# Ordering of the ScalarE and VectorE reads of the transposed input in PSUM, in a fused attention and ternary-FFN kernel with hand-placed semaphores

A Trainium2 kernel in raw Bass, reviewed for correctness before it was run.

## The reference

~~~python
import numpy as np
import jax
import jax.numpy as jnp
def _softmax(x, axis=-1):
    return jax.nn.softmax(x, axis=axis)
def _gelu(x):
    return jax.nn.gelu(x, approximate=True)
def _silu(x):
    return jax.nn.silu(x)
def _sigmoid(x):
    return jax.nn.sigmoid(x)
def _layernorm(x, axis=-1, eps=1e-05):
    m = jnp.mean(x, axis=axis, keepdims=True)
    v = jnp.var(x, axis=axis, keepdims=True)
    return (x - m) / jnp.sqrt(v + eps)
def _scatter_add(tgt, idx, src, axis=0):
    return tgt.at[idx].add(src)
def _segment_sum(src, seg, n):
    return jax.ops.segment_sum(src, seg, n)
kernel_name = 'mk_prb_d1_jaxref_r8_a59249'
def setup_inputs(seed: int=0):
    np.random.seed(seed)
    _w = jnp.asarray
    def _L0_attn_setup():
        import jax, jax.numpy as jnp
        import numpy as np
        B, S, HID = (2, 256, 128)
        H, DH = (16, 64)
        RAMP = 32
        NEG = -1000000000.0
        def _split_heads(x):
            b, s, _ = x.shape
            return x.reshape(b, s, H, DH).transpose(0, 2, 1, 3)
        key = jax.random.key(seed)
        ks = jax.random.split(key, 6)
        sc = 1.0 / np.sqrt(HID)
        return {'query': jax.random.normal(ks[0], (B, S, HID), dtype=jnp.float32), 'Wq': jax.random.normal(ks[1], (HID, H * DH), dtype=jnp.float32) * sc, 'Wk': jax.random.normal(ks[2], (HID, H * DH), dtype=jnp.float32) * sc, 'Wv': jax.random.normal(ks[3], (HID, H * DH), dtype=jnp.float32) * sc, 'Wo': jax.random.normal(ks[4], (H * DH, HID), dtype=jnp.float32) * sc, 'span_val': jax.random.uniform(ks[5], (1, H, 1, 1), dtype=jnp.float32, minval=0.0, maxval=0.2)}
    _L0_attn_in = _L0_attn_setup()
    def _L0_ffn_setup():
        import jax, jax.numpy as jnp
        import numpy as np
        B, S, D_IN, D_OUT = (16, 512, 128, 128)
        ACT_BITS = 8
        QB = float(2 ** (ACT_BITS - 1) - 1)
        key = jax.random.key(seed)
        k1, k2, k3 = jax.random.split(key, 3)
        x = jax.random.normal(k1, (B, S, D_IN), dtype=jnp.float32)
        ternary_weight = jax.random.randint(k2, (D_OUT, D_IN), 0, 3, dtype=jnp.int32)
        bias = jax.random.normal(k3, (D_OUT,), dtype=jnp.float32)
        act_scale = (jnp.max(jnp.abs(x)) / QB).astype(jnp.float32)
        return {'x': x, 'ternary_weight': ternary_weight, 'bias': bias, 'act_scale': act_scale}
    _L0_ffn_in = _L0_ffn_setup()
    _d = {'L0_attn_query': _L0_attn_in['query'], 'L0_attn_Wq': _L0_attn_in['Wq'], 'L0_attn_Wk': _L0_attn_in['Wk'], 'L0_attn_Wv': _L0_attn_in['Wv'], 'L0_attn_Wo': _L0_attn_in['Wo'], 'L0_attn_span_val': _L0_attn_in['span_val'], 'L0_ffn_ternary_weight': _L0_ffn_in['ternary_weight'], 'L0_ffn_bias': _L0_ffn_in['bias'], 'L0_ffn_act_scale': _L0_ffn_in['act_scale']}
    _x0 = _d['L0_attn_query']
    _d['L0_attn_query'] = jax.random.normal(jax.random.fold_in(jax.random.key(seed), 1), (4, 1024, 128), dtype=_x0.dtype)
    del _x0
    return _d
def reference(L0_attn_query, L0_attn_Wq, L0_attn_Wk, L0_attn_Wv, L0_attn_Wo, L0_attn_span_val, L0_ffn_ternary_weight, L0_ffn_bias, L0_ffn_act_scale):
    def _L0_attn_ref(query, Wq, Wk, Wv, Wo, span_val):
        import jax, jax.numpy as jnp
        import numpy as np
        B, S, HID = (2, 256, 128)
        H, DH = (16, 64)
        RAMP = 32
        NEG = -1000000000.0
        def _split_heads(x):
            b, s, _ = x.shape
            return x.reshape(b, s, H, DH).transpose(0, 2, 1, 3)
        q = _split_heads(query @ Wq)
        k = _split_heads(query @ Wk)
        v = _split_heads(query @ Wv)
        w = jnp.einsum('bhqd,bhkd->bhqk', q, k) / DH
        s = q.shape[2]
        causal = jnp.triu(jnp.full((s, s), NEG, dtype=w.dtype), k=1)
        w = w + causal[None, None]
        w = jax.nn.softmax(w, axis=-1)
        attn_span = jnp.float32(s)
        tmpl = jnp.arange(s, dtype=jnp.float32).reshape(1, 1, 1, s)
        mask = jnp.clip((tmpl + span_val * attn_span) / (RAMP + 1), 0.0, 1.0)
        w = w * mask
        w = w / (jnp.sum(w, axis=-1, keepdims=True) + 1e-08)
        out = jnp.einsum('bhqk,bhkd->bhqd', w, v)
        out = out.transpose(0, 2, 1, 3).reshape(out.shape[0], s, H * DH)
        return out @ Wo
    def _L0_ffn_ref(x, ternary_weight, bias, act_scale):
        import jax, jax.numpy as jnp
        import numpy as np
        B, S, D_IN, D_OUT = (16, 512, 128, 128)
        ACT_BITS = 8
        QB = float(2 ** (ACT_BITS - 1) - 1)
        scale = jnp.maximum(act_scale, 1e-05)
        x_int = jnp.clip(jnp.round(x / scale), -QB, QB)
        x_dq = jnp.nan_to_num(x_int * scale, nan=0.0, posinf=10000.0, neginf=-10000.0)
        w = ternary_weight.astype(jnp.float32) - 1.0
        return jnp.einsum('bsi,oi->bso', x_dq, w) + bias
    x = L0_attn_query
    xn = _layernorm(x, axis=-1)
    x = x + _L0_attn_ref(xn, L0_attn_Wq, L0_attn_Wk, L0_attn_Wv, L0_attn_Wo, L0_attn_span_val) + _L0_ffn_ref(xn, L0_ffn_ternary_weight, L0_ffn_bias, L0_ffn_act_scale)
    return x
_drawn_inputs = setup_inputs
def setup_inputs(seed=0):
    import zlib
    import numpy as np
    out = dict(_drawn_inputs(seed))
    spreads = {}
    factors = {'L0_attn_Wq': 8.0, 'L0_attn_Wk': 8.0, 'L0_attn_span_val': 64.0}
    for name, (base, spread) in spreads.items():
        noise = np.random.default_rng([zlib.crc32(name.encode()), seed]).standard_normal(out[name].shape)
        drawn = base * np.exp(spread * noise) if base else spread * noise
        out[name] = jnp.asarray(drawn.astype(out[name].dtype))
    for name, factor in factors.items():
        out[name] = (out[name] * factor).astype(out[name].dtype)
    return out
~~~

## The kernel before

This version failed with a data race:

~~~text
PsumBankConflict: PSUM bank conflict (core 0): DVE READ(ring) and the earlier Activation READ(ring) both use PSUM bank 0, partitions 0-31, and nothing orders them: the earlier instruction is Activation instruction #9 and engine DVE is only synchronized with Activation instructions through #8. Two engines may not access one 2048-byte PSUM bank within the same 32-partition quadrant at the same time, reads included and whether or not their bytes overlap (here partitions 0-127 on Activation and 0-127 on DVE): the bank is one single-ported RAM per partition and the hardware does not arbitrate. On trn2 the NEFF runs to completion and NRT reports TRAINIUM_NC_ERROR_TYPE_PSUM_COLLISION (NRT_EXEC_COMPLETED_WITH_ERR, code 1004), a colliding read can return corrupted data and a colliding Activation or DVE write is mostly dropped; measured for every pairing of a PE write, an Activation read or write and a DVE read or write in one block, clean across quadrants and across banks. Order the two with a semaphore wait, or put them on different banks. (neuron-cc's scheduler fences such pairs, in a pass concourse does not run; Tile serializes the accesses to each PSUM bank.)
Prior Instruction I-1907 : ACT Activation out=[dt.float32@xf_set:[[1024, 128], [1, 512]]] in=[dt.float32@ring_set:[[3072, 128], [1, 512]], 0, 1, 0] func=ActivationFunctionType.Copy  update:S[xf_done]++1
[cut]
~~~

~~~python
from contextlib import ExitStack
import concourse.bass as bass
from concourse import mybir
ALU = mybir.AluOpType
ACT = mybir.ActivationFunctionType
AX = mybir.AxisListType.X
F32 = mybir.dt.float32
F32R = mybir.dt.float32r
I32 = mybir.dt.int32
U32 = mybir.dt.uint32
P = 128
HALF = 512
RAMP = 32
EPS_LN = 1e-5
EPS_SUM = 1e-8
ACT_QB = 127.0
ROUND = 12582912.0
FLT_MAX = 3.4028234663852886e38
MASKED = -1e30
N_PAIRS = 32
PAIRS_OF_BATCH = 8
PE_PLAN = ("T Q+ K+ G11- M0+ M1+ S0 S1 S2 M2+ D1- M3+ V+ S3 S4 M4+ S5 S6 M5+ Y1- X0 M6+ M7+ S7 D0 G3 "
           "M8+ S8 S9 S10 M9+ Y0 X1 W M10+ M11+ S11 G7")
ACT_PLAN = "Z Qhi+ Khi+ E0 E1 E2 ln1- ex1- E3 E4 E5 E6 X0 E7 ln0 ex0 E8 E9 E10 X1 E11"
DVE_PLAN = ("Tc Z Qlo+ Klo+ R0+ R1+ R2+ R3+ t1- Vs+ u1- R4+ o1- R5+ Ya1- X0 R6+ R7+ t0 u0 R8+ o0 q R9+ "
            "R10+ Ya0 X1 W R11+ Rc+")
POOL_PLAN = "L0 A0 L1 A1 L2 A2 L3 A3 A4 A5 A6 A7 L8 L9 L10 L11 A8 A9 A10 A11 B"
SP_PLAN = "mrow kext+ store-"
TILES = [(0, kb) for kb in range(4)] + [(1, kb) for kb in range(8)]
NT = len(TILES)
MAX_UNITS = ([(j, 0, 128 * (j + 1)) for j in range(4)] + [(j, 0, 512) for j in range(4, 8)]
             + [(j, 512, 128 * (j - 3)) for j in range(4, 8)])
NM = len(MAX_UNITS)
GROUP_OF = {"G3": range(0, 4), "G7": range(4, 8), "G11": range(8, 12)}
STEP_OF = {0: 0, 1: 1, 2: 2, 3: 3, 5: 4, 8: 5, 9: 6}
def happens(name, i):
    if name in ("X0", "X1"):
        return i % PAIRS_OF_BATCH == PAIRS_OF_BATCH - 2 and i < N_PAIRS - PAIRS_OF_BATCH
    if name == "W":
        return i == 1
    if name == "q":
        return i % PAIRS_OF_BATCH < PAIRS_OF_BATCH - 1
    if name == "Z":
        return i in STEP_OF
    if name == "B":
        return i in (5, 7, 9)
    if name == "store":
        return i % PAIRS_OF_BATCH == PAIRS_OF_BATCH - 1
    return True
def walk(plan):
    for i in range(-1, N_PAIRS + 1):
        for word in plan.split():
            name = word.rstrip("+-")
            pair = i + (1 if word[-1] == "+" else -1 if word[-1] == "-" else 0)
            if 0 <= pair < N_PAIRS and happens(name, pair):
                yield name, pair
IN_RING = [("X", -2)] + [u for u in walk(PE_PLAN) if u[0][0] in "QKSMV"]
IN_BESIDE = [u for u in walk(PE_PLAN) if u[0][0] in "TDYXW"]
PLACE = {u: n for n, u in enumerate(IN_RING)}
PLACE_BESIDE = {u: n for n, u in enumerate(IN_BESIDE)}
NSLOT = 3
def batch_of_turn(i):
    return i // PAIRS_OF_BATCH + 1
def first_col(t):
    c, kb = TILES[t]
    return max(0, kb - 4 * c) * P
def is_diag(t):
    c, kb = TILES[t]
    return kb >= 4 * c
DIAG_UPTO = [sum(is_diag(u) for u in range(t + 1)) for t in range(NT)]
NDIAG = DIAG_UPTO[-1]
def attention_ffn(nc, x_dram, wq_dram, wk_dram, wv_dram, wo_dram, span_dram, tern_dram, bias_dram,
                  scale_dram, out_dram):
    B, S, D = x_dram.shape
    H = span_dram.shape[1]
    DH = wq_dram.shape[1] // H
    NPB = H // 2
    KB = S // P
    HB = HALF // P
    NB = B * KB
    assert D == P and DH == 64 and S == 2 * HALF and B * NPB == N_PAIRS and NPB == PAIRS_OF_BATCH
    ctx = ExitStack()
    with ctx:
        def sb(name, shape, dt=F32):
            return ctx.enter_context(nc.sbuf_tensor(name, shape, dt))
        def sem(name):
            return ctx.enter_context(nc.semaphore(name))
        x_sb = sb("x_sb", [P, NB, D])
        xn_sb = sb("xn_sb", [P, NB * P])
        x1 = sb("x1", [P, S], F32R)
        x2 = sb("x2", [P, S], F32R)
        xf = sb("xf", [P, S])
        fq = sb("fq", [P, S])
        w_raw = [sb(f"w_raw{n}", [P, H * DH]) for n in range(2)]
        w1 = [sb(f"w1_{n}", [P, H * DH], F32R) for n in range(2)]
        w2 = [sb(f"w2_{n}", [P, H * DH], F32R) for n in range(2)]
        wv = sb("wv", [P, H * DH])
        wo = sb("wo", [P, NPB, P])
        q1 = [sb(f"q1_{p}", [P, S], F32R) for p in range(2)]
        q2 = [sb(f"q2_{p}", [P, S], F32R) for p in range(2)]
        k1 = [sb(f"k1_{p}", [P, S], F32R) for p in range(2)]
        k2 = [sb(f"k2_{p}", [P, S], F32R) for p in range(2)]
        kext = [sb(f"kext{p}", [P, S], F32R) for p in range(2)]
        mrow = [sb(f"mrow{p}", [P, S], F32R) for p in range(2)]
        lnw = sb("lnw", [H, 2, S], F32R)
        v_sb = [sb(f"v_{p}", [P, KB, 2, DH]) for p in range(2)]
        NPROB = 8
        prob = [sb(f"prob_{n}", [P, 2, HALF]) for n in range(NPROB)]
        psumd = [sb(f"psumd_{c}", [P, 2, HALF]) for c in range(2)]
        lnden = sb("lnden", [P, HALF])
        r0 = [sb(f"r0_{c}", [P, HALF]) for c in range(2)]
        rden = sb("rden", [P, HALF])
        o_sb = [sb(f"o_{c}", [P, HALF]) for c in range(2)]
        rowmax = [sb(f"rowmax{p}", [P, P]) for p in range(2)]
        rowmax2 = [sb(f"rowmax2_{p}", [P, 2, HB]) for p in range(2)]
        maxrow = sb("maxrow", [2 * KB, P], F32R)
        causal = sb("causal", [P, HALF])
        ident = sb("ident", [P, P])
        ones = sb("ones", [P, DH])
        key_no = sb("key_no", [P, KB])
        span_b = sb("span_b", [P, H])
        span16 = sb("span16", [H, 1])
        mask = sb("mask", [P, NPB, KB, 2])
        wrec = sb("wrec", [P, NPB, KB, 2])
        vtab = sb("vtab", [P, NPB, KB, 2])
        tern_i = sb("tern_i", [P, P], I32)
        tern = sb("tern", [P, P])
        ternT = sb("ternT", [P, P])
        bias_b = sb("bias_b", [P, P])
        scale_b = sb("scale_b", [P, 1])
        sc = sb("sc", [P, 8])
        big = sb("big", [P, 2])
        stats = sb("stats", [P, NB, 6])
        mv = sb("mv", [P, NB, 2])
        vpe = sb("vpe", [P, NB])
        lnv = sb("lnv", [P, NB])
        rs0 = sb("rs0", [P, NB])
        rstd = sb("rstd", [P, NB])
        tmp = sb("tmp", [P, NB])
        ring = ctx.enter_context(nc.psum_tensor("ring", [P, NSLOT, 2, HALF], F32))
        beside = ctx.enter_context(nc.psum_tensor("beside", [P, HALF], F32))
        pv = ctx.enter_context(nc.psum_tensor("pv", [P, HALF], F32))
        x_landed = [sem(f"x_landed{b}") for b in range(B)]
        small_landed = sem("small_landed")
        span_landed = sem("span_landed")
        w_first_landed = sem("w_first_landed")
        w_rest_landed = sem("w_rest_landed")
        wv_landed = sem("wv_landed")
        wo_landed = sem("wo_landed")
        consts_done = sem("consts_done")
        pool_step = sem("pool_step")
        w_hi_done = sem("w_hi_done")
        w_lo_done = sem("w_lo_done")
        wgt_done = sem("wgt_done")
        lnw_done = sem("lnw_done")
        lnw_split = sem("lnw_split")
        bias_added = sem("bias_added")
        ext_done = sem("ext_done")
        var_done = sem("var_done")
        lnv_done = sem("lnv_done")
        rs0_done = sem("rs0_done")
        xn_done = sem("xn_done")
        dve_step = sem("dve_step")
        tern_done = sem("tern_done")
        ternT_done = sem("ternT_done")
        fq_step = sem("fq_step")
        turned_ready = sem("turned_ready")
        x1_done = sem("x1_done")
        x2_done = sem("x2_done")
        xf_done = sem("xf_done")
        qk_ready = sem("qk_ready")
        hi_done = sem("hi_done")
        low_done = sem("low_done")
        v_ready = sem("v_ready")
        v_done = sem("v_done")
        max_ready = sem("max_ready")
        max_read = sem("max_read")
        rowmax_done = sem("rowmax_done")
        maxrow_ready = sem("maxrow_ready")
        maxrow_done = sem("maxrow_done")
        mrow_landed = [sem(f"mrow_landed{p}") for p in range(2)]
        kext_landed = [sem(f"kext_landed{p}") for p in range(2)]
        scores_ready = sem("scores_ready")
        exp_done = sem("exp_done")
        sel_done = sem("sel_done")
        acc_done = sem("acc_done")
        pv_done = sem("pv_done")
        den_ready = sem("den_ready")
        lnden_done = sem("lnden_done")
        r0_done = sem("r0_done")
        newton_done = sem("newton_done")
        rden_done = sem("rden_done")
        o_done = sem("o_done")
        y_ready = sem("y_ready")
        y_added = sem("y_added")
        out_stored = sem("out_stored")
        ternT_ready = sem("ternT_ready")
        apart = sem("apart")
        block = ctx.enter_context(nc.Block())
        NCONST = 4
        FQ_STEPS = 7
        def slot(name, i):
            return PLACE[name, i] % NSLOT
        def tiles_upto(i, t):
            return i * NT + t + 1
        def halves_upto(i, c):
            return i * 2 + c + 1
        def wait_apart(engine, sem, value):
            engine.wait_ge(sem, value)
            engine.sem_inc(apart, 1)
        @block.sync
        def _(sp):
            def load_input(b):
                sp.dma_start(x_sb[:, b * KB:(b + 1) * KB, :],
                             x_dram[b, :, :].rearrange("(n p) d -> p n d", p=P)).then_inc(x_landed[b], 16)
            load_input(0)
            for n, w in enumerate((wq_dram, wk_dram)):
                sp.dma_start(w_raw[n][:, 0:P], w[:, 0:P]).then_inc(w_first_landed, 16)
            sp.dma_start(wv[:, :], wv_dram[:, :]).then_inc(wv_landed, 16)
            for n, w in enumerate((wq_dram, wk_dram)):
                sp.dma_start(w_raw[n][:, P:H * DH], w[:, P:H * DH]).then_inc(w_rest_landed, 16)
            for b in range(1, B):
                load_input(b)
            sp.dma_start(wo[:, :, :], wo_dram.rearrange("(n p) d -> p n d", p=P)).then_inc(wo_landed, 16)
            def place_key_weights(i, p):
                if i >= 2:
                    sp.wait_ge(exp_done, tiles_upto(i - 2, NT - 1))
                else:
                    sp.wait_ge(lnw_split, 2)
                    sp.wait_ge(ext_done, 4 * (i + 1))
                for h in range(2):
                    head = (i % NPB) * 2 + h
                    sp.dma_start(kext[p][h * DH + 1:h * DH + 3, :].bitcast(F32),
                                 lnw[head:head + 1, :, :].bitcast(F32)).then_inc(kext_landed[p], 16)
            def place_maxrow(i, p):
                if i >= 2:
                    sp.wait_ge(exp_done, tiles_upto(i - 2, NT - 1))
                sp.wait_ge(maxrow_done, i + 1)
                for h in range(2):
                    sp.dma_start(mrow[p][h * DH:h * DH + 1, :].bitcast(F32),
                                 maxrow[h * KB:(h + 1) * KB, :].bitcast(F32)).then_inc(mrow_landed[p], 16)
            def store(b, n0, n1):
                sp.dma_start(out_dram[b, n0 * P:n1 * P, :].rearrange("(n p) d -> p n d", p=P),
                             x_sb[:, b * KB + n0:b * KB + n1, :]).then_inc(out_stored, 16)
            for name, i in walk(SP_PLAN):
                if name == "mrow":
                    place_maxrow(i, i % 2)
                elif name == "kext":
                    place_key_weights(i, i % 2)
                else:
                    b = i // NPB
                    sp.wait_ge(y_added, halves_upto(i, 0))
                    store(b, 0, HB)
                    sp.wait_ge(y_added, halves_upto(i, 1))
                    store(b, HB, KB)
            sp.wait_ge(out_stored, 16 * 2 * B)
        @block.gpsimd
        def _(pool):
            g = nc.gpsimd
            g.memset(ident[:, :], 0.0).then_inc(pool_step, 1)
            g.memset(causal[:, :], 0.0).then_inc(pool_step, 1)
            g.iota(key_no[:, :], [[P, KB]], base=0, channel_multiplier=1,
                   allow_small_or_imprecise_dtypes=True).then_inc(consts_done, 1)
            pool.wait_ge(pool_step, 2)
            g.affine_select(out=ident[:, :], in_=ident[:, :], compare_op=ALU.not_equal, fill=1.0,
                            base=0, pattern=[[-1, P]], channel_multiplier=1).then_inc(consts_done, 1)
            g.affine_select(out=causal[:, HALF - P:HALF], in_=causal[:, HALF - P:HALF], compare_op=ALU.is_ge,
                            fill=MASKED, base=0, pattern=[[-1, P]], channel_multiplier=1
                            ).then_inc(consts_done, 1)
            g.memset(ones[:, :], 1.0).then_inc(consts_done, 1)
            def split_weights(n, cols, landed, value):
                pool.wait_ge(landed, value)
                g.tensor_scalar(w1[n][:, cols], w_raw[n][:, cols], 1.0, None, ALU.mult).then_inc(w_hi_done, 1)
            def rest_of_weights(n, cols, count):
                pool.wait_ge(w_hi_done, count)
                g.tensor_tensor(w2[n][:, cols], w_raw[n][:, cols], w1[n][:, cols].bitcast(F32), ALU.subtract
                                ).then_inc(w_lo_done, 1)
            for n in range(2):
                split_weights(n, slice(0, P), w_first_landed, 32)
            for n in range(2):
                rest_of_weights(n, slice(0, P), 2)
            wgt = fq[0:H, :]
            g.iota(wgt, [[1, S]], base=0, channel_multiplier=0,
                   allow_small_or_imprecise_dtypes=True).then_inc(pool_step, 1)
            pool.wait_ge(span_landed, 32)
            g.tensor_scalar(span16[:, :], span16[:, :], float(S), None, ALU.mult).then_inc(pool_step, 1)
            pool.wait_ge(pool_step, 4)
            g.tensor_scalar(wgt, wgt, span16[:, 0:1], 1.0 / (RAMP + 1), ALU.add, ALU.mult
                            ).then_inc(pool_step, 1)
            pool.wait_ge(pool_step, 5)
            g.tensor_scalar(wgt, wgt, 0.0, 1.0, ALU.max, ALU.min).then_inc(pool_step, 1)
            pool.wait_ge(pool_step, 6)
            g.tensor_scalar(wgt, wgt, EPS_SUM, None, ALU.add).then_inc(wgt_done, 1)
            pool.wait_ge(lnw_done, 1)
            g.tensor_scalar(wgt, wgt, float(DH), None, ALU.mult).then_inc(pool_step, 1)
            pool.wait_ge(pool_step, 7)
            g.tensor_scalar(lnw[:, 0, :], wgt, 1.0, None, ALU.mult).then_inc(lnw_split, 1)
            pool.wait_ge(lnw_split, 1)
            g.tensor_tensor(lnw[:, 1, :], wgt, lnw[:, 0, :].bitcast(F32), ALU.subtract).then_inc(lnw_split, 1)
            for n in range(2):
                split_weights(n, slice(P, H * DH), w_rest_landed, 32)
            for n in range(2):
                rest_of_weights(n, slice(P, H * DH), 4)
            def add_bias(b):
                pool.wait_ge(small_landed, 48)
                pool.wait_ge(xn_done, KB * (b + 1))
                rows = x_sb[:, b * KB:(b + 1) * KB, :]
                g.tensor_tensor(rows, rows, bias_b[:, :].unsqueeze(1).to_broadcast([P, KB, P]), ALU.add
                                ).then_inc(bias_added, 1)
            add_bias(0)
            def select(i, t):
                lo = first_col(t)
                pool.wait_ge(exp_done, tiles_upto(i, t))
                d = prob[(i * NT + t) % NPROB][:, :, lo:lo + P]
                g.affine_select(out=d, in_=d, compare_op=ALU.is_ge, fill=0.0, base=0,
                                pattern=[[0, 2], [1, P]], channel_multiplier=-1).then_inc(sel_done, 1)
            def add(i, t):
                c, kb = TILES[t]
                lo = first_col(t)
                pr = prob[(i * NT + t) % NPROB]
                before = prob[(i * NT + t - 1) % NPROB]
                acc = psumd[c]
                if c == 1 and kb == 0:
                    return
                if i > 0 and kb == (0 if c == 0 else 1):
                    pool.wait_ge(den_ready, halves_upto(i - 1, c))
                if is_diag(t):
                    pool.wait_ge(sel_done, i * NDIAG + DIAG_UPTO[t])
                else:
                    pool.wait_ge(exp_done, tiles_upto(i, t))
                if kb == 0:
                    g.tensor_scalar(acc[:, :, 0:P], pr[:, :, 0:P], 1.0, None, ALU.mult)
                elif kb == 1:
                    g.tensor_tensor(acc[:, :, lo:HALF], before[:, :, lo:HALF], pr[:, :, lo:HALF], ALU.add
                                    ).then_inc(acc_done, 2)
                else:
                    pool.wait_ge(acc_done, i * NT + t)
                    g.tensor_tensor(acc[:, :, lo:HALF], acc[:, :, lo:HALF], pr[:, :, lo:HALF], ALU.add
                                    ).then_inc(acc_done, 1)
            for name, i in walk(POOL_PLAN):
                if name[0] == "L":
                    select(i, int(name[1:]))
                elif name[0] == "A":
                    add(i, int(name[1:]))
                else:
                    add_bias((5, 7, 9).index(i) + 1)
        @block.scalar
        def _(act):
            a = nc.scalar
            act.dma_start(span_b[:, :], span_dram.rearrange("a h b c -> (a b c) h").to_broadcast([P, H])
                          ).then_inc(span_landed, 16)
            act.dma_start(span16[:, :], span_dram.rearrange("a h b c -> h (a b c)")).then_inc(span_landed, 16)
            for dst, src in ((bias_b[:, :], bias_dram.unsqueeze(0).to_broadcast([P, P])),
                             (scale_b[:, :], scale_dram.to_broadcast([P, 1])),
                             (tern_i[:, :], tern_dram[:, :])):
                act.dma_start(dst, src).then_inc(small_landed, 16)
            a.preload_act_table_set("natural_log_exp_and_others")
            def rstd_start(group, blocks):
                act.wait_ge(var_done, group)
                a.activation(lnv[:, blocks], vpe[:, blocks], ACT.Ln).then_inc(lnv_done, 1)
                act.wait_ge(lnv_done, group)
                a.activation(rs0[:, blocks], lnv[:, blocks], ACT.Exp, scale=-0.5).then_inc(rs0_done, 1)
            def turned(b, c, src):
                cols = slice(c * HALF, (c + 1) * HALF)
                if b > 0 and c == 0:
                    act.wait_ge(v_ready, b * NPB)
                    act.wait_ge(fq_step, (b - 1) * FQ_STEPS + 1)
                act.wait_ge(turned_ready, 2 * b + c + 1)
                a.activation(x1[:, cols], src, ACT.Copy).then_inc(x1_done, 1)
                a.activation(xf[:, cols], src, ACT.Copy).then_inc(xf_done, 1)
            def high_parts(i, p, name):
                s = slot(name, i)
                act.wait_ge(qk_ready, 2 * i + "QK".index(name) + 1)
                dst = (q1 if name == "Q" else k1)[p]
                a.activation(dst[:, :], ring[:, s, :, :].rearrange("p c n -> p (c n)"), ACT.Copy
                             ).then_inc(hi_done, 1)
            def exps(i, t):
                lo = first_col(t)
                n = i * NT + t
                act.wait_ge(scores_ready, tiles_upto(i, t))
                if n >= NPROB:
                    act.wait_ge(pv_done, n - NPROB + 1)
                    act.wait_ge(acc_done, n - NPROB + 1)
                a.activation(prob[n % NPROB][:, :, lo:HALF], ring[:, slot(f"S{t}", i), :, lo:HALF], ACT.Exp,
                             scale=1.0 / DH).then_inc(exp_done, 1)
            def logarithms(i, c):
                act.wait_ge(den_ready, halves_upto(i, c))
                a.activation(lnden[:, :], beside[:, :], ACT.Ln).then_inc(lnden_done, 1)
            def inverses(i, c):
                act.wait_ge(lnden_done, halves_upto(i, c))
                a.activation(r0[c][:, :], lnden[:, :], ACT.Exp, scale=-1.0).then_inc(r0_done, 1)
            rstd_start(1, slice(0, KB))
            for c in range(2):
                turned(0, c, ring[:, slot("X", -2), c, :])
            act.wait_ge(wgt_done, 1)
            a.activation(fq[0:H, :], fq[0:H, :], ACT.Ln).then_inc(lnw_done, 1)
            for name, i in walk(ACT_PLAN):
                if name in ("Qhi", "Khi"):
                    high_parts(i, i % 2, name[0])
                elif name[0] == "E":
                    exps(i, int(name[1:]))
                elif name[:2] == "ln":
                    logarithms(i, int(name[2:]))
                elif name[:2] == "ex":
                    inverses(i, int(name[2:]))
                elif name[0] == "X":
                    turned(batch_of_turn(i), int(name[1:]), beside[:, :])
                elif i == 5:
                    rstd_start(2, slice(KB, NB))
        @block.vector
        def _(dve):
            v = nc.vector
            steps = [0]
            def then(ins):
                steps[0] += 1
                ins.then_inc(dve_step, 1)
                dve.wait_ge(dve_step, steps[0])
            def statistics(b):
                dve.wait_ge(x_landed[b], 16)
                for n in range(b * KB, (b + 1) * KB):
                    last = v.bn_stats(stats[:, n, :], x_sb[:, n, :])
                then(last)
            def variances(n0, n1):
                for n in range(n0, n1):
                    last = v.bn_aggr(mv[:, n, :], stats[:, n, :])
                then(last)
                v.tensor_scalar(vpe[:, n0:n1], mv[:, n0:n1, 1], EPS_LN, None, ALU.add).then_inc(var_done, 1)
            def rstd_finish(group, bl):
                dve.wait_ge(rs0_done, group)
                then(v.tensor_tensor(tmp[:, bl], rs0[:, bl], rs0[:, bl], ALU.mult))
                then(v.tensor_tensor(tmp[:, bl], tmp[:, bl], vpe[:, bl], ALU.mult))
                then(v.tensor_scalar(tmp[:, bl], tmp[:, bl], -0.5, 1.5, ALU.mult, ALU.add))
                then(v.tensor_tensor(rstd[:, bl], rs0[:, bl], tmp[:, bl], ALU.mult))
            def normalise(b):
                for n in range(b * KB, (b + 1) * KB):
                    v.tensor_scalar(xn_sb[:, n * P:(n + 1) * P], x_sb[:, n, :], mv[:, n, 0:1],
                                    rstd[:, n:n + 1], ALU.subtract, ALU.mult).then_inc(xn_done, 1)
            def turned(b, c, src):
                cols = slice(c * HALF, (c + 1) * HALF)
                dve.wait_ge(x1_done, 2 * b + c + 1)
                v.tensor_tensor(x2[:, cols], src, x1[:, cols].bitcast(F32), ALU.subtract).then_inc(x2_done, 1)
            def quantisation_scale():
                dve.wait_ge(small_landed, 48)
                then(v.tensor_scalar(sc[:, 0:1], scale_b[:, :], 1e-5, None, ALU.max))
                v.memset(big[:, 0:1], 1e4)
                v.memset(big[:, 1:2], -1e4)
                v.memset(sc[:, 2:3], 0.0)
                v.memset(sc[:, 3:4], 1.0)
                then(v.tensor_scalar(sc[:, 4:5].bitcast(U32), scale_b[:, :], FLT_MAX, None, ALU.is_le))
                v.copy_predicated(sc[:, 2:3], sc[:, 4:5].bitcast(U32), sc[:, 0:1])
                then(v.copy_predicated(sc[:, 3:4], sc[:, 4:5].bitcast(U32), sc[:, 0:1]))
                then(v.reciprocal(sc[:, 5:6], sc[:, 3:4]))
                v.tensor_scalar(tern[:, :], tern_i[:, :], -1.0, None, ALU.add).then_inc(tern_done, 1)
            def quantise(b, step):
                over = xn_sb[:, b * S:(b + 1) * S].bitcast(U32)
                if b or step > 1:
                    dve.wait_ge(fq_step, b * FQ_STEPS + (step - 1))
                else:
                    dve.wait_ge(lnw_split, 2)
                if step == 1:
                    ins = v.tensor_scalar(fq[:, :], xf[:, :], sc[:, 5:6], ACT_QB, ALU.mult, ALU.min)
                elif step == 2:
                    ins = v.tensor_scalar(fq[:, :], fq[:, :], -ACT_QB, ROUND, ALU.max, ALU.add)
                elif step == 3:
                    ins = v.tensor_scalar(fq[:, :], fq[:, :], -ROUND, sc[:, 2:3], ALU.add, ALU.mult)
                elif step == 4:
                    ins = v.tensor_scalar(over, fq[:, :], FLT_MAX, None, ALU.is_gt)
                elif step == 5:
                    ins = v.copy_predicated(fq[:, :], over, big[:, 0:1].to_broadcast([P, S]))
                elif step == 6:
                    ins = v.tensor_scalar(over, fq[:, :], -FLT_MAX, None, ALU.is_lt)
                else:
                    ins = v.copy_predicated(fq[:, :], over, big[:, 1:2].to_broadcast([P, S]))
                ins.then_inc(fq_step, 1)
            def layer_norm_rest(step):
                if step == 0:
                    quantisation_scale()
                if step < 3:
                    statistics(step + 1)
                if step == 3:
                    variances(KB, NB)
                elif step == 4:
                    rstd_finish(2, slice(KB, NB))
                if step > 3:
                    normalise(step - 3)
            def low_parts(i, p, name):
                s = slot(name, i)
                hi, lo = (q1, q2) if name == "Q" else (k1, k2)
                dve.wait_ge(hi_done, 2 * i + "QK".index(name) + 1)
                v.tensor_tensor(lo[p][:, :], ring[:, s, :, :].rearrange("p c n -> p (c n)"),
                                hi[p][:, :].bitcast(F32), ALU.subtract).then_inc(low_done, 1)
            def weighted_values(i, p):
                s = slot("V", i)
                dve.wait_ge(v_ready, i + 1)
                if i >= 2:
                    dve.wait_ge(pv_done, tiles_upto(i - 2, NT - 1))
                v.tensor_tensor(v_sb[p][:, :, :, :],
                                ring[:, s, :, :].rearrange("p c (k h d) -> p (c k) h d", k=HB, h=2),
                                vtab[:, i % NPB, :, :].unsqueeze(3).to_broadcast([P, KB, 2, DH]),
                                ALU.mult).then_inc(v_done, 1)
            def maxima(i, p, m):
                j, k0, n = MAX_UNITS[m]
                s = slot(f"M{m}", i)
                maxes = rowmax[p][:, 0:2 * KB].rearrange("p (h j) -> p h j", h=2)
                dst = maxes[:, :, j:j + 1] if k0 == 0 else rowmax2[p][:, :, j - HB:j - HB + 1]
                wait_apart(dve, max_ready, i * NM + m + 1)
                if k0 + n == (j + 1) * P:
                    for h in range(2):
                        last = v.tensor_tensor_reduce(
                            out=ring[:, s, h, 0:n], in0=ring[:, s, h, 0:n], in1=causal[:, HALF - n:HALF],
                            scale=1.0, scalar=MASKED, op0=ALU.add, op1=ALU.max, accum_out=dst[:, h, :])
                else:
                    last = v.tensor_reduce(dst[:, :, 0], ring[:, s, :, 0:n], axis=AX, op=ALU.max)
                last.then_inc(max_read, 1)
            def combine_maxima(i, p):
                dve.wait_ge(max_read, (i + 1) * NM)
                late = rowmax[p][:, 0:2 * KB].rearrange("p (h j) -> p h j", h=2)[:, :, HB:KB]
                v.tensor_tensor(late, late, rowmax2[p][:, :, :], ALU.max).then_inc(rowmax_done, 1)
            def maxima_out(i):
                dve.wait_ge(maxrow_ready, i + 1)
                if i > 0:
                    dve.wait_ge(mrow_landed[1 - i % 2], 32 * ((i + 1) // 2))
                v.tensor_copy(maxrow[:, :], beside[0:2 * KB, 0:P]).then_inc(maxrow_done, 1)
            def newton_first(i, c):
                dve.wait_ge(r0_done, halves_upto(i, c))
                v.tensor_tensor(beside[:, :], beside[:, :], r0[c][:, :], ALU.mult).then_inc(newton_done, 1)
            def newton_second(i, c):
                dve.wait_ge(newton_done, halves_upto(i, c))
                v.scalar_tensor_tensor(out=rden[:, :], in0=beside[:, :], scalar=2.0, in1=r0[c][:, :],
                                       op0=ALU.subtract, op1=ALU.mult).then_inc(rden_done, 1)
            def normalise_values(i, c):
                dve.wait_ge(rden_done, halves_upto(i, c))
                dve.wait_ge(pv_done, tiles_upto(i, HB - 1 if c == 0 else NT - 1))
                v.scalar_tensor_tensor(out=o_sb[c][:, :], in0=pv[:, :], scalar=-1.0, in1=rden[:, :],
                                       op0=ALU.mult, op1=ALU.mult).then_inc(o_done, 1)
            def add_output(i, c):
                b = i // NPB
                dve.wait_ge(y_ready, halves_upto(i, c))
                dve.wait_ge(bias_added, b + 1)
                rows = x_sb[:, b * KB + c * HB:b * KB + (c + 1) * HB, :]
                v.tensor_tensor(rows, rows, beside[:, :].rearrange("p (n d) -> p n d", n=HB),
                                ALU.add).then_inc(y_added, 1)
            for p in range(2):
                v.memset(kext[p][:, :].bitcast(F32), 0.0)
                then(v.memset(mrow[p][:, :].bitcast(F32), 0.0))
                for h in range(2):
                    v.memset(kext[p][h * DH:h * DH + 1, :].bitcast(F32), -1.0).then_inc(ext_done, 1)
                    v.memset(mrow[p][h * DH:h * DH + 3, :].bitcast(F32), 1.0).then_inc(ext_done, 1)
                v.memset(rowmax[p][:, :], 0.0)
            statistics(0)
            variances(0, KB)
            rstd_finish(1, slice(0, KB))
            normalise(0)
            dve.wait_ge(consts_done, NCONST)
            dve.wait_ge(span_landed, 32)
            then(v.tensor_scalar(span_b[:, :], span_b[:, :], float(S), None, ALU.mult))
            for h in range(H):
                last = v.tensor_scalar(mask[:, h // 2, :, h % 2], key_no[:, :], span_b[:, h:h + 1],
                                       1.0 / (RAMP + 1), ALU.add, ALU.mult)
            then(last)
            then(v.tensor_scalar(mask[:, :, :, :], mask[:, :, :, :], 0.0, 1.0, ALU.max, ALU.min))
            for c in range(2):
                turned(0, c, ring[:, slot("X", -2), c, :])
            then(v.tensor_scalar(wrec[:, :, :, :], mask[:, :, :, :], EPS_SUM, None, ALU.add))
            then(v.reciprocal(wrec[:, :, :, :], wrec[:, :, :, :]))
            then(v.tensor_tensor(vtab[:, :, :, :], mask[:, :, :, :], wrec[:, :, :, :], ALU.mult))
            for name, i in walk(DVE_PLAN):
                if name in ("Qlo", "Klo"):
                    low_parts(i, i % 2, name[0])
                elif name == "Vs":
                    weighted_values(i, i % 2)
                elif name == "Rc":
                    combine_maxima(i, i % 2)
                elif name[0] == "R":
                    maxima(i, i % 2, int(name[1:]))
                elif name == "Tc":
                    maxima_out(i)
                elif name[0] == "t":
                    newton_first(i, int(name[1:]))
                elif name[0] == "u":
                    newton_second(i, int(name[1:]))
                elif name[0] == "o":
                    normalise_values(i, int(name[1:]))
                elif name[:2] == "Ya":
                    add_output(i, int(name[2:]))
                elif name == "q":
                    quantise(i // NPB, i % NPB + 1)
                elif name[0] == "X":
                    turned(batch_of_turn(i), int(name[1:]), beside[:, :])
                elif name == "Z":
                    layer_norm_rest(STEP_OF[i])
                else:
                    dve.wait_ge(ternT_ready, 1)
                    v.tensor_copy(ternT[:, :], beside[:, 0:P]).then_inc(ternT_done, 1)
        @block.tensor
        def _(pe):
            t_ = nc.tensor
            def slot_left(name, i):
                n = PLACE[name, i]
                if n < NSLOT:
                    return
                unit, j = IN_RING[n - NSLOT]
                if unit[0] == "S":
                    pe.wait_ge(exp_done, tiles_upto(j, int(unit[1:])))
                elif unit[0] == "M":
                    pe.wait_ge(max_read, j * NM + int(unit[1:]) + 1)
                elif unit in "QK":
                    pe.wait_ge(low_done, 2 * j + "QK".index(unit) + 1)
                elif unit == "V":
                    pe.wait_ge(v_done, j + 1)
                else:
                    pe.wait_ge(x2_done, 2)
                    pe.wait_ge(xf_done, 2)
            def beside_left(name, i):
                n = PLACE_BESIDE[name, i]
                if n == 0:
                    return
                unit, j = IN_BESIDE[n - 1]
                if unit == "T":
                    pe.wait_ge(maxrow_done, j + 1)
                elif unit[0] == "D":
                    pe.wait_ge(rden_done, halves_upto(j, int(unit[1:])))
                elif unit[0] == "Y":
                    pe.wait_ge(y_added, halves_upto(j, int(unit[1:])))
                elif unit[0] == "X":
                    pe.wait_ge(x2_done, 2 * batch_of_turn(j) + int(unit[1:]) + 1)
                    pe.wait_ge(xf_done, 2 * batch_of_turn(j) + int(unit[1:]) + 1)
                else:
                    pe.wait_ge(ternT_done, 1)
            def turn(b, c, out):
                pe.wait_ge(xn_done, b * KB + (c + 1) * HB)
                for k in range(HB):
                    n = b * KB + c * HB + k
                    last = t_.transpose(out[:, k * P:(k + 1) * P], xn_sb[:, n * P:(n + 1) * P], ident[:, :])
                last.then_inc(turned_ready, 1)
            def projection(i, name):
                s = slot(name, i)
                n = "QK".index(name)
                cols = slice((i % NPB) * P, (i % NPB + 1) * P)
                if name == "Q":
                    pe.wait_ge(w_lo_done, 2 if i == 0 else 4)
                for c in range(2):
                    if name == "Q":
                        pe.wait_ge(x2_done, 2 * (i // NPB) + c + 1)
                    rows = slice(c * HALF, (c + 1) * HALF)
                    t_.matmul(ring[:, s, c, :], w1[n][:, cols], x1[:, rows], start=True, stop=False)
                    t_.matmul(ring[:, s, c, :], w1[n][:, cols], x2[:, rows], start=False, stop=False)
                    last = t_.matmul(ring[:, s, c, :], w2[n][:, cols], x1[:, rows], start=False, stop=True)
                last.then_inc(qk_ready, 1)
            def values(i):
                s = slot("V", i)
                pe.wait_ge(wv_landed, 16)
                for kb in range(KB):
                    last = t_.matmul(ring[:, s, kb // HB, (kb % HB) * P:(kb % HB + 1) * P],
                                     xf[:, kb * P:(kb + 1) * P], wv[:, (i % NPB) * P:(i % NPB + 1) * P],
                                     start=True, stop=True)
                last.then_inc(v_ready, 1)
            def max_unit(i, p, m):
                j, k0, n = MAX_UNITS[m]
                s = slot(f"M{m}", i)
                if m == 0:
                    pe.wait_ge(hi_done, 2 * i + 2)
                for h in range(2):
                    rows = slice(h * DH, (h + 1) * DH)
                    last = t_.matmul(ring[:, s, h, 0:n], q1[p][rows, j * P:(j + 1) * P],
                                     k1[p][rows, k0:k0 + n], start=True, stop=True)
                last.then_inc(max_ready, 1)
            def turn_maxima(i, p):
                pe.wait_ge(rowmax_done, i + 1)
                t_.transpose(beside[:, 0:P], rowmax[p][:, :], ident[:, :]
                             ).then_inc(maxrow_ready, 1)
            def scores_of(i, p, t):
                c, kb = TILES[t]
                s = slot(f"S{t}", i)
                lo = first_col(t)
                cols = slice(c * HALF + lo, (c + 1) * HALF)
                keys = slice(kb * P, (kb + 1) * P)
                if t == 0:
                    pe.wait_ge(low_done, 2 * i + 2)
                    if i < 2:
                        pe.wait_ge(ext_done, 4 * (i + 1))
                    pe.wait_ge(kext_landed[p], 32 * (i // 2 + 1))
                    pe.wait_ge(mrow_landed[p], 32 * (i // 2 + 1))
                parts = ((k1, q1), (k1, q2), (k2, q1), (kext, mrow))
                for at, (k, q) in enumerate(parts):
                    for h in range(2):
                        rows = slice(h * DH, (h + 1) * DH)
                        last = t_.matmul(ring[:, s, h, lo:HALF], k[p][rows, keys], q[p][rows, cols],
                                         start=(at == 0), stop=(at == len(parts) - 1))
                last.then_inc(scores_ready, 1)
            def value_products(i, p, t):
                c, kb = TILES[t]
                lo = first_col(t)
                if is_diag(t):
                    pe.wait_ge(sel_done, i * NDIAG + DIAG_UPTO[t])
                else:
                    pe.wait_ge(exp_done, tiles_upto(i, t))
                if kb == 0 and (c == 1 or i > 0):
                    pe.wait_ge(o_done, halves_upto(i, 0) if c == 1 else halves_upto(i - 1, 1))
                if t == 0:
                    pe.wait_ge(v_done, i + 1)
                for h in range(2):
                    last = t_.matmul(pv[h * DH:(h + 1) * DH, lo:HALF], v_sb[p][:, kb, h, :],
                                     prob[(i * NT + t) % NPROB][:, h, lo:HALF], start=(kb == 0),
                                     stop=(kb == HB * (c + 1) - 1))
                last.then_inc(pv_done, 1)
            def denominators(i, c):
                pe.wait_ge(acc_done, tiles_upto(i, HB - 1 if c == 0 else NT - 1))
                for h in range(2):
                    last = t_.matmul(beside[h * DH:(h + 1) * DH, :], ones[:, :], psumd[c][:, h, :],
                                     start=True, stop=True)
                last.then_inc(den_ready, 1)
            def output_projection(i, c):
                with_ffn = i % NPB == NPB - 1
                pe.wait_ge(o_done, halves_upto(i, c))
                if i == 0 and c == 0:
                    pe.wait_ge(wo_landed, 16)
                if with_ffn:
                    pe.wait_ge(ternT_done, 1)
                    pe.wait_ge(fq_step, (i // NPB + 1) * FQ_STEPS)
                for k in range(HB):
                    out = beside[:, k * P:(k + 1) * P]
                    last = t_.matmul(out, o_sb[c][:, k * P:(k + 1) * P], wo[:, i % NPB, :], start=True,
                                     stop=not with_ffn)
                    if with_ffn:
                        last = t_.matmul(out, fq[:, c * HALF + k * P:c * HALF + (k + 1) * P], ternT[:, :],
                                         start=False, stop=True)
                last.then_inc(y_ready, 1)
            pe.wait_ge(consts_done, NCONST)
            for c in range(2):
                turn(0, c, ring[:, slot("X", -2), c, :])
            for name, i in walk(PE_PLAN):
                if (name, i) in PLACE:
                    slot_left(name, i)
                elif (name, i) in PLACE_BESIDE:
                    beside_left(name, i)
                if name in GROUP_OF:
                    for t in GROUP_OF[name]:
                        value_products(i, i % 2, t)
                elif name == "T":
                    turn_maxima(i, i % 2)
                elif name in "QK":
                    projection(i, name)
                elif name == "V":
                    values(i)
                elif name[0] == "S":
                    scores_of(i, i % 2, int(name[1:]))
                elif name[0] == "M":
                    max_unit(i, i % 2, int(name[1:]))
                elif name[0] == "D":
                    denominators(i, int(name[1:]))
                elif name[0] == "Y":
                    output_projection(i, int(name[1:]))
                elif name[0] == "X":
                    turn(batch_of_turn(i), int(name[1:]), beside[:, :])
                else:
                    pe.wait_ge(tern_done, 1)
                    t_.transpose(beside[:, 0:P], tern[:, :], ident[:, :]).then_inc(ternT_ready, 1)
_INS = ["L0_attn_query", "L0_attn_Wq", "L0_attn_Wk", "L0_attn_Wv", "L0_attn_Wo", "L0_attn_span_val",
        "L0_ffn_ternary_weight", "L0_ffn_bias", "L0_ffn_act_scale"]
def kernel(**inputs):
    import concourse.bacc as bacc
    import numpy as np
    from concourse.bass_utils import run_bass_kernel_spmd
    nc = bacc.Bacc("TRN2", target_bir_lowering=False, num_devices=1)
    arrays, args = {}, []
    for name in _INS:
        a = np.ascontiguousarray(inputs[name])
        if a.ndim == 0:
            a = a.reshape(1, 1)
        arrays[f"in_{name}"] = a
        args.append(nc.dram_tensor(f"in_{name}", a.shape, mybir.dt.from_np(a.dtype), kind="ExternalInput").ap())
    shape = inputs["L0_attn_query"].shape
    args.append(nc.dram_tensor("out_0", shape, F32, kind="ExternalOutput").ap())
    attention_ffn(nc, *args)
    r = run_bass_kernel_spmd(nc, [arrays], core_ids=[0])
    return r.results[0]["out_0"]
~~~

## The change

Each transposed half of the normalised input sits in one PSUM bank. ScalarE copies it twice, to `x1` and `xf`, and VectorE then subtracts `x1` from it to get `x2`. The change makes VectorE wait for the second copy (`xf_done`) rather than the first, so that the two engines never read the bank together. `x2_done` then stands for all three readers, so TensorE's separate `xf_done` waits are dropped.

~~~diff
--- before.py
+++ after.py
@@ -436,9 +436,9 @@
                     v.tensor_scalar(xn_sb[:, n * P:(n + 1) * P], x_sb[:, n, :], mv[:, n, 0:1],
                                     rstd[:, n:n + 1], ALU.subtract, ALU.mult).then_inc(xn_done, 1)
             def turned(b, c, src):
                 cols = slice(c * HALF, (c + 1) * HALF)
-                dve.wait_ge(x1_done, 2 * b + c + 1)
+                dve.wait_ge(xf_done, 2 * b + c + 1)
                 v.tensor_tensor(x2[:, cols], src, x1[:, cols].bitcast(F32), ALU.subtract).then_inc(x2_done, 1)
             def quantisation_scale():
                 dve.wait_ge(small_landed, 48)
                 then(v.tensor_scalar(sc[:, 0:1], scale_b[:, :], 1e-5, None, ALU.max))
@@ -609,9 +609,8 @@
                 elif unit == "V":
                     pe.wait_ge(v_done, j + 1)
                 else:
                     pe.wait_ge(x2_done, 2)
-                    pe.wait_ge(xf_done, 2)
             def beside_left(name, i):
                 n = PLACE_BESIDE[name, i]
                 if n == 0:
                     return
@@ -623,9 +622,8 @@
                 elif unit[0] == "Y":
                     pe.wait_ge(y_added, halves_upto(j, int(unit[1:])))
                 elif unit[0] == "X":
                     pe.wait_ge(x2_done, 2 * batch_of_turn(j) + int(unit[1:]) + 1)
-                    pe.wait_ge(xf_done, 2 * batch_of_turn(j) + int(unit[1:]) + 1)
                 else:
                     pe.wait_ge(ternT_done, 1)
             def turn(b, c, out):
                 pe.wait_ge(xn_done, b * KB + (c + 1) * HB)
~~~

## The check

The check is the build for the chip, then a run in the instruction-level simulator with its race detector on. The run must end, and the outputs must be finite and agree with the reference within bounds. The ways it can end:

A. it passes
B. a data race: two accesses to the same memory (SBUF, PSUM or DRAM) that nothing orders, a PSUM bank conflict among them
C. a semaphore race: a wait that different increments can meet, or an increment or clear that is not ordered with a wait and can change what the wait sees
D. deadlock or hang: instructions wait on each other for ever, whether the build finds the cycle, the simulator stops, or the run times out
E. NaN or inf turns up in an output or on the way
F. wrong values: finite, but they differ from the reference by more than the check allows
G. a read of memory that was never written or still holds another tile's data, or an access out of bounds
H. the build refuses the kernel: no space, an operand or instruction that the hardware rules do not allow, or a check of the builder such as low-precision accumulation
I. the chip stops the program with an error

## The review, before the run

**The changed ordering.** In ACT's `turned`, the `x1` copy is issued before the `xf` copy, and both read `src`. ScalarE completes in order, so `dve.wait_ge(xf_done, 2 * b + c + 1)` covers both the `x1` data and the end of ACT's reads of the bank. ACT then moves to the other half, which is another bank in the ring case. In the `beside` case PE's next write to the bank is gated by `x2_done`. The Trainium skill's PSUM page counts two reads by different engines on one bank and quadrant as a collision; that pair is now ordered.

**Dropped PE waits.** `x2_done` is incremented after DVE has seen `xf_done`, so PE inherits ACT's progress. `values` reads `xf` only after Q has waited for `x2_done` on both halves. `quantise` step 1 reads `xf` after DVE's own wait. `x1_done` now has no waiter, which is harmless.

**Rewriting `x1`/`x2`/`xf`.** ACT waits `v_ready, b * NPB` and `fq_step, (b - 1) * FQ_STEPS + 1`. V(8b-1) precedes X0 in PE's plan. Safe.

**Other PSUM users.**
- Q and K: DVE waits `hi_done`, PE waits `low_done`.
- S waits `exp_done`, M waits `max_read`, V waits `v_done`.
- D: `newton_first` waits `r0_done`, which follows ACT's Ln read.
- `pv` is released by `o_done`.

No unordered pair found.

**Counts.**
- `acc_done` goes 2, 3, 4, 6, …, 12 per pair. Tiles 0 and 4 are covered by the +2 of the next tile, which also reads them.
- `sel_done` is 8 per pair and `max_ready` 12 per pair.
- DMA semaphores are waited only at full totals, and the next increments are ordered behind the waiters.

**SBUF reuse.** `prob` waits for `pv_done` and `acc_done`. `fq` is rewritten after `Ya1-`, which follows PE's last read. `kext` and `mrow` wait for `exp_done` of pair i-2. Safe.

**Numerics.** The shift by the approximate row maximum cancels in the ratio. The weights `mask + EPS_SUM` with `vtab` reproduce the reference's denominator.

**In-order plans against each other: the least trusted place.** The earlier failure stopped at ACT instruction #9, so nothing of the main loop has been exercised.

PE's plan ends `M9+ Y0 X1 W M10+ M11+ S11 G7`. DVE's ends `R9+ R10+ Ya0 X1 W R11+ Rc+`. In iteration 1, `W` happens:
- The previous user of `beside` is Y0(1), so `beside_left("W", 1)` executes `pe.wait_ge(y_added, halves_upto(1, 0))`, which waits for 3.
- `y_added` stands at 2, from Ya0(0) and Ya1(0). The third increment is Ya0(1).
- Before Ya0(1), DVE must pass R10(2): `wait_apart(dve, max_ready, i * NM + m + 1)` with i=2, m=10, which waits for 35.
- PE has issued max units through M9(2), so `max_ready` is 34. M10(2) comes after W(1) in PE's stream.

PE waits for DVE's Ya0(1), and DVE waits for PE's M10(2). No other instruction increments either semaphore, and both queues are in order. The cycle is certain, whatever the timing. ACT then stalls at E11(1), and Pool and SP stall behind it.

The same cycle would occur at X1 in pairs 6, 14 and 22: PE would wait for `y_added` 13 while DVE waits for `max_ready` 95. Iteration 0 escapes because neither X1 nor W happens there; T(1) waits for Y0(0) only after M10 and M11 have been issued. X0 is safe too, since `Ya1-` precedes `R6+` on DVE just as `Y1- X0` precedes `M6+` on PE.

The diff does not touch the plans, so the cycle remains. An earlier race would have to be in the prologue or in iterations -1 to 1, and the checks above found none.

Chances: A 3%, B 4%, C 1%, D 89%, E 0.5%, F 1%, G 0.5%, H 0.5%, I 0.5%

Forecast: D

## The result

The version deadlocked.

~~~text
DeadlockException: Deadlock detected!
simulate(): machine quiescent with 6 timeline(s) still parked — deadlock:
  core 0 I-2015: parked on SemWait { wait: SyncWait { sync_type: semaphore, id: 145, ant_name: Some("scores_ready"), wait_mode: sem_ge_imm, wait_value: Some(24), wait_reg: None }, receive_overhead_ns: 4 }
  core 0 I-4152: parked on SemWait { wait: SyncWait { sync_type: semaphore, id: 136, ant_name: Some("max_ready"), wait_mode: sem_ge_imm, wait_value: Some(35), wait_reg: None }, receive_overhead_ns: 11 }
  core 0 I-431: parked on SemWait { wait: SyncWait { sync_type: semaphore, id: 146, ant_name: Some("exp_done"), wait_mode: sem_ge_imm, wait_value: Some(24), wait_reg: None }, receive_overhead_ns: 35 }
  core 0 I-433: parked on DeviceAcquire { device: Engine { engine: Pool, component: WAIT_STAGE }, role: OTHER, parts: DeviceParts { mask: 65535, mode: 0 } }
  core 0 I-7037: parked on SemWait { wait: SyncWait { sync_type: semaphore, id: 157, ant_name: Some("y_added"), wait_mode: sem_ge_imm, wait_value: Some(3), wait_reg: None }, receive_overhead_ns: 12 }
  core 0 I-81: parked on SemWait { wait: SyncWait { sync_type: semaphore, id: 140, ant_name: Some("maxrow_done"), wait_mode: sem_ge_imm, wait_value: Some(3), wait_reg: None }, receive_overhead_ns: 0 }
  Core 0: PE waits for DVE, DVE waits for PE.
  Core 0: PE is stuck at I-7037 (EventSemaphore, just before kernel.py:756): y_added (Sem157) is 2 and must be >= 3. DVE I-4157 (TensorTensor, kernel.py:541) would add 1, but comes 6 instructions after I-4152, where DVE is stuck; 61 more instructions would add to it.
  Core 0: DVE is stuck at I-4152 (EventSemaphore, just before kernel.py:509): max_ready (Sem136) is 34 and must be >= 35. PE I-7041 (Matmult, kernel.py:663) would add 1, but comes 3 instructions after I-7037, where PE is stuck; 349 more instructions would add to it.
  Core 0: PL is stuck at I-431 (TensorScalarAffineSelect, kernel.py:315): exp_done (Sem146) is 23 and must be >= 24. ACT I-2016 (Activation, kernel.py:384) would add 1, but comes 1 instruction after I-2015, where ACT is stuck; 360 more instructions would add to it.
  Core 0: SP is stuck at I-81 (DMACopy, kernel.py:240): maxrow_done (Sem140) is 2 and must be >= 3. DVE I-4168 (TensorCopy, kernel.py:523) would add 1, but comes 15 instructions after I-4152, where DVE is stuck; 29 more instructions would add to it.
[cut]
~~~

## The repair

A later version passed the same check. Against the failing version:

~~~diff
--- before.py
+++ after.py
@@ -20,7 +20,7 @@
 N_PAIRS = 32
 PAIRS_OF_BATCH = 8
 PE_PLAN = ("T Q+ K+ G11- M0+ M1+ S0 S1 S2 M2+ D1- M3+ V+ S3 S4 M4+ S5 S6 M5+ Y1- X0 M6+ M7+ S7 D0 G3 "
-           "M8+ S8 S9 S10 M9+ Y0 X1 W M10+ M11+ S11 G7")
+           "M8+ S8 S9 S10 M9+ Y0 M10+ M11+ X1 W S11 G7")
 ACT_PLAN = "Z Qhi+ Khi+ E0 E1 E2 ln1- ex1- E3 E4 E5 E6 X0 E7 ln0 ex0 E8 E9 E10 X1 E11"
 DVE_PLAN = ("Tc Z Qlo+ Klo+ R0+ R1+ R2+ R3+ t1- Vs+ u1- R4+ o1- R5+ Ya1- X0 R6+ R7+ t0 u0 R8+ o0 q R9+ "
             "R10+ Ya0 X1 W R11+ Rc+")
~~~

## Why

The fault is the order of words in `PE_PLAN` against the order in `DVE_PLAN`. The printed change touches neither, so the fault was already in the version before it. That version stopped at the PSUM conflict between ACT's `xf` copy and DVE's subtraction, both reading `ring` in the prologue, before the loop over the plans reached the point described here.

PE's plan ended `M9+ Y0 X1 W M10+ M11+ S11 G7`. DVE's plan has `R9+` and then `R10+ Ya0 X1 W R11+ Rc+`. Each engine executes its own list in order. In the trip with i = 1, `X1` does not happen but `W` does (`return i == 1`), and words with `+` work on pair 2.

**PE in that trip.** It issues M9(2) and Y0(1), then reaches W(1). The user of `beside` before W(1) is Y0(1), so `beside_left` runs `pe.wait_ge(y_added, halves_upto(j, int(unit[1:])))` with j = 1 and half 0. The value is 1·2 + 0 + 1 = 3. M10(2) stands after W(1) in PE's list.

**DVE in that trip.** It finishes R9(2) and reaches R10(2), which runs `wait_apart(dve, max_ready, i * NM + m + 1)` with i = 2, NM = 12, m = 10. The value is 35. Ya0(1), which would make `y_added` 3, stands after R10(2) in DVE's list.

**The counts.** `max_ready` is 24 from pairs 0 and 1 plus 10 from M0(2) to M9(2), so 34. `y_added` is 2, from Ya0(0) and Ya1(0). PE waits for Ya0(1), which DVE holds behind R10(2). DVE waits for M10(2), which PE holds behind W(1).

These are the values in the tool's message: `y_added (Sem157) is 2 and must be >= 3` and `max_ready (Sem136) is 34 and must be >= 35`. The later increments the tool counts also stand behind the two stuck waits, since only `add_output` raises `y_added` and only `max_unit` raises `max_ready`.

**The other parked engines follow from this.**
- ACT is at E11(1): `scores_ready` 24 = 1·12 + 11 + 1, and S11(1) stands after W(1) on PE.
- Pool is at L11(1), which needs ACT's `exp_done` 24.
- SP needs `maxrow_done` 3, from DVE's `Tc` for pair 2, which stands after R10(2).

**The repair.** The only line changed is the second string of `PE_PLAN`, now `M8+ S8 S9 S10 M9+ Y0 M10+ M11+ X1 W S11 G7`. PE now issues M10(2) before it waits for `y_added` 3. DVE's R10(2) can then pass, Ya0(1) follows, and W(1) gets its bank.

M10 and M11 do not need `X1` or `W`. They use `ring`, whose order of users (`… S9 S10 M9 M10 M11 S11`) is unchanged by the move. Their slots are released by the exponentials of S9 and S10, and `ACT_PLAN` places E9 and E10 before `X1`. DVE's R11(2) follows its `W` and finds M11(2) already issued.

This is a cure: the cycle is gone whatever the timing, no wait was removed, and the version passed the same check.

The same order would have closed the same cycle at `X1` in pairs 6, 14 and 22. In pair 6, PE would wait for `y_added` 13 while DVE waits for `max_ready` 95 with 94 raised. No run reached those trips with the old order (not run); the new order removes them too.

The change under review, `dve.wait_ge(xf_done, 2 * b + c + 1)` and the two dropped `xf_done` waits on PE, has nothing to do with the deadlock. The run got past the earlier conflict, and the passing version keeps these lines.

The evidence does not say whether moving `Ya0` ahead of `R10+` on DVE would also have passed (not run).

## On a chip

A chip would hang as well: two in-order instruction streams each hold the increment the other waits for, at any timing, and the run would end in an execution timeout. This rests on the code's order and on the Trainium skill's page on debugging hangs, which names unsatisfiable semaphore waits as a cause; no run on a chip is shown.

## The review in hindsight

The review named the cause, the place and the exact values. The step that decided it was laying the two plan tails side by side, `M9+ Y0 X1 W M10+ M11+ S11 G7` against `R9+ R10+ Ya0 X1 W R11+ Rc+`, and putting numbers to the two waits: 3 against 2, and 35 against 34. It also did not let the earlier failure stand as evidence for the main loop, since that run had stopped in the prologue.

One detail is off. "ACT then stalls at E11(1), and Pool and SP stall behind it" is right for Pool, but SP waits for `maxrow_done`, which DVE raises in `maxima_out`. SP therefore hangs behind DVE's stall at R10(2), not behind ACT. "No other instruction increments either semaphore" is loosely put: later instructions do, but they stand behind the two stuck waits.

## What to carry to other kernels

When a fix removes an early failure, treat everything after that point as never run, and check it even though the change does not touch it. Where each engine follows its own ordered plan, lay the plans side by side at each trip that has a rare step, and for each wait find where the needed increment stands in the other engine's list. Here a step that happens only at i = 1 turned a harmless order into a cycle, which the trip before it could not show.
